# A change to a kernel

A Trainium2 kernel in Tile for eight cores. Each change is traced through the code before it is run; then its result is given, and at the end why.

## The inputs

From the reference program:

~~~python
kernel_name = 'mk_adj_resnorm_d4_adj_r2_9e31ba'
~~~

The reference program's inputs, by name, type and shape, before any split over the cores:

~~~text
x: bfloat16 [4096, 64]
adj: bfloat16 [4096, 4096]
L0_gnn_W: bfloat16 [64, 64]
L0_gnn_b: bfloat16 [64]
L1_gnn_W: bfloat16 [64, 64]
L1_gnn_att_self: bfloat16 [8, 8]
L1_gnn_att_neigh: bfloat16 [8, 8]
L1_gnn_bias: bfloat16 [8, 8]
L2_gnn_weight: bfloat16 [4, 64, 64]
~~~

## The kernel

This version passes the check below.

~~~python
from concourse import mybir, bass
BF = mybir.dt.bfloat16
F32 = mybir.dt.float32
AF = mybir.ActivationFunctionType
ALU = mybir.AluOpType
AX = mybir.AxisListType
ET = mybir.EngineType
CORES = [list(range(8))]
RCL = 1.0e13
N_ACT, N_POOL = 100, 40
EVACS = {2 * k + 1: (3 + (k + 1) // 2, (k + 1) % 2) for k in range(9)}
DMA_JT = [jt for jt in range(3, 32) if jt % 4 != 1]
FILL_AHEAD, ADD_AHEAD = 7, 4
EARLY = {jt: 1 for jt in DMA_JT if jt < 8}
BIG = 1.0e30
N_SAFE = 30.0
def input_shard_spec():
    return {"x": (("core_a", "core_b", "hbm"), None)}
def plan_units():
    plan, a_done, p_done = [], 0, 0
    for jt in range(32):
        a_want = 4 if jt < 4 or jt > 30 else 16 + (N_ACT - 20) * (jt - 3) / 27 - a_done
        n_act = max(0, min(4, round(a_want)))
        a_done += n_act
        p_want = N_POOL * min(1.0, (jt + 1.5) / 28) - p_done
        n_pool = max(0, min(4, round(p_want))) if jt < 29 else 0
        p1 = min(n_pool, 4 - n_act)
        p0 = 0 if jt in DMA_JT else n_pool - p1
        p_done += p0 + p1
        plan.append((n_act, p0, p1))
    return plan
def kernel(tc, ins, outs):
    nc = tc.nc
    x, adj, out = ins["x"], ins["adj"], outs[0]
    V, S, G, T, SP = nc.vector, nc.scalar, nc.gpsimd, nc.tensor, nc.sync
    with tc.sbuf_pool(name="big", bufs=1) as big, tc.sbuf_pool(name="small", bufs=1) as sm, \
         tc.psum_pool(name="pa", bufs=1) as psa, tc.psum_pool(name="pb", bufs=5) as psb, \
         tc.manual_schedule(engines={ET.PE, ET.DVE, ET.Activation, ET.Pool, ET.SP}):
        wf_cm = tc.sbuf_pool(name="wf", bufs=1)
        wfp = wf_cm.__enter__()
        acp_cm = tc.sbuf_pool(name="acp", bufs=1)
        acp = acp_cm.__enter__()
        S.preload_act_table_set("natural_log_exp_and_others")
        a_n = [big.tile([128, 4, 512], BF, name=f"a_n{R}") for R in range(8)]
        at = [big.tile([128, 4, 512], BF, name=f"at{R}") for R in range(8)]
        ac = [acp.tile([128, 4, 512], BF, name=f"ac{R}") for R in range(8)]
        pid = SP.partition_id()
        adjc = adj[:, bass.ds(pid * 512, 512)].rearrange("(r p t) j -> p r t j", p=128, t=4)
        adjr = adj[bass.ds(pid * 512, 512), :].rearrange("(p t) j -> p t j", t=4)
        xb0 = sm.tile([128, 4, 64], BF, name="xb0")
        S.dma_start(out=xb0[:], in_=x[:, :].rearrange("(p t) f -> p t f", t=4))
        w0 = sm.tile([64, 64], BF, name="w0")
        S.dma_start(out=w0[:], in_=ins["L0_gnn_W"][:, :])
        w1 = sm.tile([64, 80], BF, name="w1")
        S.dma_start(out=w1[:, 0:64], in_=ins["L1_gnn_W"][:, :])
        for R in range(8):
            SP.dma_start(out=ac[R][:], in_=adjc[:, R, :, :])
        for R in range(2):
            SP.dma_start(out=a_n[R][:], in_=adjr[:, :, R * 512:(R + 1) * 512])
        asn = sm.tile([64, 2], BF, name="asn")
        G.dma_start(out=asn[:, 0:1], in_=ins["L1_gnn_att_self"][:, :].rearrange("h d -> (h d)").unsqueeze(1))
        G.dma_start(out=asn[:, 1:2], in_=ins["L1_gnn_att_neigh"][:, :].rearrange("h d -> (h d)").unsqueeze(1))
        b0 = sm.tile([128, 64], BF, name="b0")
        G.dma_start(out=b0[:], in_=ins["L0_gnn_b"][:].unsqueeze(0).to_broadcast((128, 64)))
        b1 = sm.tile([1, 64], BF, name="b1")
        G.dma_start(out=b1[:], in_=ins["L1_gnn_bias"][:, :].rearrange("h d -> (h d)").unsqueeze(0))
        w2 = sm.tile([128, 4, 64], BF, name="w2")
        for half in range(2):
            G.dma_start(out=w2[64 * half:64 * half + 64, :, :], in_=ins["L2_gnn_weight"][:, :, :].rearrange("k i o -> i k o"))
        ident = sm.tile([128, 128], BF, name="ident")
        V.memset(ident[:], 1.0)
        hm = sm.tile([64, 8], F32, name="hm")
        V.memset(hm[:], 1.0)
        G.affine_select(out=ident[:], in_=ident[:], pattern=[[-1, 128]], compare_op=ALU.is_equal, fill=0.0, base=0, channel_multiplier=1)
        G.affine_select(out=hm[:], in_=hm[:], pattern=[[-8, 8]], compare_op=ALU.is_ge, fill=0.0, base=0, channel_multiplier=1)
        G.affine_select(out=hm[:], in_=hm[:], pattern=[[8, 8]], compare_op=ALU.is_ge, fill=0.0, base=7, channel_multiplier=-1)
        eps = sm.tile([128, 1], F32, name="eps")
        V.memset(eps[:], 1e-5)
        nbig = sm.tile([128, 1], F32, name="nbig")
        V.memset(nbig[:], -BIG)
        ones = sm.tile([128, 128], BF, name="ones")
        V.memset(ones[:], 1.0)
        zeros = sm.tile([128, 512], BF, name="zeros")
        V.memset(zeros[:], 0.0)
        sel = sm.tile([128, 4, 9], BF, name="sel")
        V.tensor_copy(out=sel[:], in_=ident[:].rearrange("p (q e) -> p q e", q=4)[:, :, 0:9])
        xwf = sm.tile([128, 4, 64], F32, name="xwf")
        xg = [[sm.tile([128, 8, 2, 64], BF, name=f"xg{i}{hf}") for hf in range(2)] for i in range(3)]
        xo = sm.tile([128, 8, 4, 64], BF, name="xo")
        gth = sm.tile([128, 8, 4, 8], BF, name="gth")
        gv = sm.tile([128, 8, 4, 145], BF, name="gv")
        def half(tl, hf):
            return tl[:, 2 * hf:2 * hf + 2, :]
        pools = [sm]
        def small(name, shape, dt=F32):
            return pools[-1].tile(shape, dt, name=name)
        wcount = [0]
        def warm(n):
            if n <= 0:
                return
            wcount[0] += 1
            pw = psb.tile([128, 512], F32, name="pt")
            for _ in range(n):
                T.matmul(pw[:], lhsT=ident[:], rhs=zeros[:], start=True, stop=True)
        def ln_stats(xin, st, mv):
            for t in range(4):
                V.bn_stats(out=st[:, t, :], in_=xin[:, t, :])
            for t in range(4):
                V.bn_aggr(out=mv[:, t, :], in_=st[:, t, :])
        def ln_rstd(mv, rs):
            S.activation(out=rs[:], in_=mv[:, :, 1], func=AF.Ln, bias=eps[:])
            S.activation(out=rs[:], in_=rs[:], func=AF.Exp, scale=-0.5)
        def ln_apply(xin, mean, rs, o, hf):
            for t in (2 * hf, 2 * hf + 1):
                V.tensor_scalar(out=o[:, t, :], in0=xin[:, t, :], scalar1=mean(t), scalar2=rs[:, t:t + 1], op0=ALU.subtract, op1=ALU.mult)
        shared = [gth[:], gv[:], xo[:]] + [g[:] for pair in xg for g in pair]
        with tc.collective(replica_groups=CORES, shared_outs=shared, sems=15) as cc:
            sems = list(cc.sems)
            def ag(o, i):
                s = sems.pop()
                inc = cc.remote_dma_broadcast_einops(o, i, remote_sem=s, repeat="R P T F -> S P R T F")
                cc.wait_inc(s, inc, acquire=[o])
            pwt = psa.tile([64, 64], BF, name="b0")
            T.transpose(pwt[:], w1[:, 0:64], ident[0:64, 0:64])
            wt = small("wt", [64, 64], BF)
            V.tensor_copy(out=wt[:], in_=pwt[:])
            pxt = psa.tile([64, 512], BF, name="b0")
            for t in range(4):
                T.transpose(pxt[:, t * 128:(t + 1) * 128], xb0[:, t, :], ident[:])
            xt0 = small("xt0", [64, 512], BF)
            V.tensor_copy(out=xt0[:], in_=pxt[:])
            pxw = psa.tile([128, 4, 64], F32, name="b1")
            for t in range(4):
                T.matmul(pxw[:, t, :], lhsT=xt0[:, t * 128:(t + 1) * 128], rhs=w0[:], start=True, stop=True)
            V.tensor_copy(out=xwf[:], in_=pxw[:])
            asel = small("asel", [64, 16], BF)
            V.tensor_tensor(out=asel[:, 0:8], in0=hm[:], in1=asn[:, 0:1].to_broadcast((64, 8)), op=ALU.mult)
            V.tensor_tensor(out=asel[:, 8:16], in0=hm[:], in1=asn[:, 1:2].to_broadcast((64, 8)), op=ALU.mult)
            pwa = psa.tile([64, 16], F32, name="b1")
            T.matmul(pwa[:], lhsT=wt[:], rhs=asel[:], start=True, stop=True)
            V.tensor_copy(out=w1[:, 64:80], in_=pwa[:])
            wrep = small("wrep", [64, 8, 128], BF)
            V.tensor_copy(out=wrep[:], in_=w1[:, 64:72].unsqueeze(2).to_broadcast((64, 8, 128)))
            b1x = small("b1x", [1, 4, 80], BF)
            V.memset(b1x[:], 0.0)
            V.tensor_copy(out=b1x[:, :, 0:64], in_=b1[:].unsqueeze(1).to_broadcast((1, 4, 64)))
            wc01 = small("wc01", [128, 64], BF)
            V.tensor_copy(out=wc01[0:64, :], in_=w2[0:64, 0, :])
            V.tensor_tensor(out=wc01[64:128, :], in0=w2[64:128, 1, :], in1=w2[64:128, 3, :], op=ALU.subtract)
            wc3 = small("wc3", [128, 64], BF)
            V.tensor_scalar(out=wc3[:], in0=w2[:, 3, :], scalar1=2.0, scalar2=None, op0=ALU.mult)
            pdeg = psa.tile([128, 4], F32, name="b2")
            T.matmul(pdeg[:], lhsT=ident[:], rhs=zeros[:, 0:4], start=True, stop=False, skip_group_check=True)
            for R in range(8):
                for u in range(4):
                    for t in range(4):
                        T.matmul(pdeg[:, t:t + 1], lhsT=ac[R][:, u, t::4], rhs=ones[:, 0:1], start=False, stop=R == 7 and u == 3, skip_group_check=True)
            deg = small("deg", [128, 4])
            msk = small("msk", [128, 4])
            dinv = small("dinv", [128, 4])
            zb = small("zb", [128, 4, 64], BF)
            V.tensor_scalar(out=deg[:], in0=pdeg[:], scalar1=1.0, scalar2=1e-18, op0=ALU.add, op1=ALU.max)
            V.tensor_scalar(out=msk[:], in0=pdeg[:], scalar1=-1.0, scalar2=None, op0=ALU.is_gt)
            S.activation(out=deg[:], in_=deg[:], func=AF.Ln)
            S.activation(out=deg[:], in_=deg[:], func=AF.Exp, scale=-0.5)
            V.tensor_tensor(out=xwf[:], in0=xwf[:], in1=msk[:].unsqueeze(2).to_broadcast((128, 4, 64)), op=ALU.mult)
            for hf in range(2):
                V.tensor_tensor(out=half(zb, hf), in0=half(xwf, hf), in1=deg[:, 2 * hf:2 * hf + 2].unsqueeze(2).to_broadcast((128, 2, 64)), op=ALU.mult)
                ag(xg[0][hf][:], half(zb, hf))
            V.tensor_tensor(out=dinv[:], in0=deg[:], in1=msk[:], op=ALU.mult)
            V.tensor_copy(out=a_n[2][:, 0, 0:1], in_=zb[:, 2, 0:1])
            for R in range(2, 8):
                SP.dma_start(out=a_n[R][:], in_=adjr[:, :, R * 512:(R + 1) * 512])
            def transposes(R, engs):
                for h2 in range(2):
                    pt = psb.tile([128, 2, 512], BF, name="pt")
                    for u in range(2):
                        for t in range(4):
                            T.transpose(pt[:, u, t * 128:(t + 1) * 128], a_n[R][:, t, 2 * h2 + u::4], ident[:])
                    if engs[h2] == "v":
                        V.tensor_copy(out=at[R][:, 2 * h2:2 * h2 + 2, :], in_=pt[:])
                    else:
                        S.copy(out=at[R][:, 2 * h2:2 * h2 + 2, :], in_=pt[:])
            for R in range(2):
                transposes(R, "va")
            wtiles = {}
            def new_fill(jt):
                wtiles[jt, 0] = wfp.tile([128, 4, 512], BF, name="wf", bufs=9)
                return wtiles[jt, 0]
            def minus_big(eng, jt, w, q):
                if eng is V:
                    V.tensor_scalar(out=w[:, q, :], in0=at[jt // 4][:, jt % 4, :], scalar1=1.0, scalar2=BIG, op0=ALU.subtract, op1=ALU.mult)
                else:
                    S.activation(out=w[:, q, :], in_=at[jt // 4][:, jt % 4, :], func=AF.Identity, scale=BIG, bias=nbig[:])
            for jt, by_act in EARLY.items():
                w = new_fill(jt)
                for q in range(4):
                    minus_big(S if q < by_act else V, jt, w, q)
            psum0 = [psa.tile([128, 2, 64], F32, name=f"b{1 + k}") for k in range(2)]
            for k in range(2):
                T.matmul(psum0[k][:].rearrange("p t f -> p (t f)"), lhsT=ident[:], rhs=half(zb, k).rearrange("p t f -> p (t f)"), start=True, stop=False, skip_group_check=True)
            for hf in range(2):
                for t in range(4):
                    for R in range(8):
                        for u in range(2):
                            T.matmul(psum0[t // 2][:, t % 2, :], lhsT=ac[R][:, 2 * hf + u, t::4], rhs=xg[0][hf][:, R, u, :], start=False, stop=hf == 1 and R == 7 and u == 1, skip_group_check=True)
            acp_cm.__exit__(None, None, None)
            h0 = small("h0", [128, 4, 64])
            x1b = small("x1b", [128, 4, 64], BF)
            x1f = small("x1f", [128, 4, 64])
            st0, mv0, rs0 = small("st0", [128, 4, 6]), small("mv0", [128, 4, 2]), small("rs0", [128, 4])
            def tr_half(R, h2, eng):
                pt = psb.tile([128, 2, 512], BF, name="pt")
                for u in range(2):
                    for t in range(4):
                        T.transpose(pt[:, u, t * 128:(t + 1) * 128], a_n[R][:, t, 2 * h2 + u::4], ident[:])
                (V.tensor_copy if eng == "v" else S.copy)(out=at[R][:, 2 * h2:2 * h2 + 2, :], in_=pt[:])
            for hf in range(2):
                V.tensor_tensor(out=half(h0, hf), in0=psum0[hf][:], in1=dinv[:, 2 * hf:2 * hf + 2].unsqueeze(2).to_broadcast((128, 2, 64)), op=ALU.mult)
                if hf:
                    V.bn_aggr(out=mv0[:, 0, :], in_=st0[:, 0, :])
                V.tensor_tensor(out=half(h0, hf), in0=half(h0, hf), in1=b0[:].unsqueeze(1).to_broadcast((128, 2, 64)), op=ALU.add)
                if hf:
                    V.bn_aggr(out=mv0[:, 1, :], in_=st0[:, 1, :])
                V.scalar_tensor_tensor(out=half(h0, hf), in0=half(h0, hf), scalar=0.0, in1=half(xb0, hf), op0=ALU.max, op1=ALU.add)
                for t in (2 * hf, 2 * hf + 1):
                    V.bn_stats(out=st0[:, t, :], in_=h0[:, t, :])
            for t in (2, 3):
                V.bn_aggr(out=mv0[:, t, :], in_=st0[:, t, :])
            tr_half(2, 0, "a")
            ln_rstd(mv0, rs0)
            tr_half(2, 1, "a")
            tr_half(3, 0, "a")
            acc = [psa.tile([128, 512], F32, name=("b0", "b1")[g]) for g in range(2)]
            for g in range(2):
                T.matmul(acc[g][:], lhsT=ident[:], rhs=zeros[:], start=True, stop=False, skip_group_check=True)
            po = psa.tile([128, 4, 72], F32, name="b2")
            T.matmul(po[:].rearrange("p t f -> p (t f)"), lhsT=ident[:], rhs=zeros[:, 0:288], start=True, stop=False, skip_group_check=True)
            pxt1 = psb.tile([64, 512], BF, name="pt")
            xt1 = small("xt1", [64, 512], BF)
            pf = psb.tile([128, 4, 80], F32, name="pt")
            T.matmul(pf[:].rearrange("p t f -> p (t f)"), lhsT=ones[0:1, :], rhs=b1x[:].rearrange("p t f -> p (t f)"), start=True, stop=False, skip_group_check=True)
            for hf in range(2):
                ln_apply(h0, lambda t: mv0[:, t, 0:1], rs0, x1b, hf)
                for t in (2 * hf, 2 * hf + 1):
                    T.transpose(pxt1[:, t * 128:(t + 1) * 128], x1b[:, t, :], ident[:])
            for hf in range(2):
                V.tensor_copy(out=xt1[:, 256 * hf:256 * hf + 256], in_=pxt1[:, 256 * hf:256 * hf + 256])
                for t in (2 * hf, 2 * hf + 1):
                    T.matmul(pf[:, t, :], lhsT=xt1[:, t * 128:(t + 1) * 128], rhs=w1[:], start=False, stop=True, skip_group_check=True)
            beta, rr, thf = small("beta", [128, 4, 8]), small("rr", [128, 4, 8]), small("thf", [128, 4, 8])
            payt = small("payt", [128, 4, 8], BF)
            payv = small("payv", [128, 4, 145], BF)
            ag(xo[:], x1b[:])
            S.activation(out=thf[:], in_=pf[:, :, 72:80], func=AF.Exp, scale=-0.8)
            S.activation(out=beta[:], in_=pf[:, :, 72:80], func=AF.Exp)
            S.activation(out=rr[:], in_=pf[:, :, 64:72], func=AF.Exp, scale=0.8)
            V.tensor_scalar(out=payt[:], in0=thf[:], scalar1=-1.0, scalar2=None, op0=ALU.mult)
            ag(gth[:], payt[:])
            diag = small("diag", [128, 4, 4, 128], BF)
            def make_diag(k):
                if k >= 2:
                    G.tensor_tensor(out=diag[:, :, k, :], in0=ident[:].unsqueeze(1).to_broadcast((128, 4, 128)), in1=rr[:, :, 4 + k:5 + k].to_broadcast((128, 4, 128)), op=ALU.mult)
                    return
                for t in range(4):
                    V.tensor_scalar(out=diag[:, t, k, :], in0=ident[:], scalar1=rr[:, t, 4 + k:5 + k], scalar2=None, op0=ALU.mult)
            rb = [sm.tile([128, 4, 512], BF, name=f"rb{g}") for g in range(2)]
            def rb_pe(g, q):
                pr = psb.tile([128, 512], F32, name="pt")
                T.matmul(pr[:], lhsT=wrep[:, 4 * g + q, :], rhs=xt1[:], start=True, stop=True)
                S.activation(out=rb[g][:, q, :], in_=pr[:], func=AF.Exp, scale=0.8)
            def rb_clamp(g):
                V.tensor_scalar(out=rb[g][:], in0=rb[g][:], scalar1=RCL, scalar2=1.0 / RCL, op0=ALU.min, op1=ALU.max)
            for q in range(4):
                rb_pe(0, q)
            for q in range(4):
                rb_pe(1, q)
            payV = payv[:, :, 0:72].rearrange("p t (h e) -> p t h e", e=9)
            payD = payv[:, :, 72:144].rearrange("p t (h e) -> p t h e", e=9)
            fv = pf[:, :, 0:64].rearrange("p t (h d) -> p t h d", d=8)
            V.tensor_tensor(out=payV[:, :, :, 0:8], in0=fv, in1=beta[:].unsqueeze(3).to_broadcast((128, 4, 8, 8)), op=ALU.mult)
            V.tensor_copy(out=payV[:, :, :, 8], in_=beta[:])
            V.tensor_scalar(out=rr[:], in0=rr[:], scalar1=RCL, scalar2=1.0 / RCL, op0=ALU.min, op1=ALU.max)
            make_diag(0)
            make_diag(1)
            big_n, flag = small("big_n", [128, 4, 8]), small("flag", [1, 1], mybir.dt.int32)
            flag_p = small("flag_p", [128, 1], BF)
            S.activation(out=big_n[:], in_=pf[:, :, 72:80], func=AF.Square)
            V.tensor_reduce(out=payv[:, :, 144], in_=big_n[:], axis=AX.X, op=ALU.max)
            G.tensor_tensor(out=payD, in0=payV, in1=thf[:].unsqueeze(3).to_broadcast((128, 4, 8, 9)), op=ALU.mult)
            ag(gv[:], payv[:])
            make_diag(2)
            make_diag(3)
            rb_clamp(0)
            wk_cm = tc.sbuf_pool(name="work", bufs=1)
            wk = wk_cm.__enter__()
            gthv = gth[:].rearrange("p r t h -> p (r t) h")
            def dve_ts(jt, g, qs):
                w = wtiles[jt, g]
                for q in qs:
                    src = w if g == 0 and jt in DMA_JT else rb[g]
                    V.tensor_scalar(out=w[:, q, :], in0=src[:, q, :], scalar1=gthv[:, jt, 4 * g + q:4 * g + q + 1], scalar2=0.0, op0=ALU.add, op1=ALU.max)
            def mask(jt, g, npool, n):
                w = wtiles[jt, g]
                a = at[jt // 4][:, jt % 4, :].unsqueeze(1)
                if npool:
                    G.tensor_tensor(out=w[:, 0:npool, :], in0=w[:, 0:npool, :], in1=a.to_broadcast((128, npool, 512)), op=ALU.mult)
                if n > npool:
                    V.tensor_tensor(out=w[:, npool:n, :], in0=w[:, npool:n, :], in1=a.to_broadcast((128, n - npool, 512)), op=ALU.mult)
            def act_unit(jt, k):
                pd = psb.tile([128, 512], F32, name="pt")
                for t in range(4):
                    T.matmul(pd[:, t * 128:(t + 1) * 128], lhsT=a_n[jt // 4][:, t, jt % 4::4], rhs=diag[:, t, k, :], start=True, stop=True)
                S.activation(out=wtiles[jt, 1][:, k, :], in_=pd[:], func=AF.Relu, bias=gthv[:, jt, 4 + k:5 + k])
            def final(jt, g):
                w = wtiles[jt, g]
                for q in range(4):
                    h = 4 * g + q
                    T.matmul(acc[g][32 * q:32 * q + 9, :], lhsT=gv[:, jt // 4, jt % 4, 9 * h:9 * h + 9], rhs=w[:, q, :], start=False, stop=False, skip_group_check=True, tile_position=(0, 32 * q))
            def delta(jt):
                for t in range(4):
                    T.matmul(po[:, t, :], lhsT=at[jt // 4][:, jt % 4, t * 128:(t + 1) * 128], rhs=gv[:, jt // 4, jt % 4, 72:144], start=False, stop=False, skip_group_check=True)
            def fill(jt):
                w = new_fill(jt)
                minus_big(V, jt, w, 0)
                SP.dma_start(out=w[:, 1:4, :], in_=w[:, 0:1, :].to_broadcast((128, 3, 512)))
            def add(jt):
                G.dma_start(out=wtiles[jt, 0][:], in_=rb[0][:], accum_op=ALU.add)
            def exact_attention():
                with tc.sbuf_pool(name="exact", bufs=1) as ex:
                    w1n = ex.tile([64, 8, 128], BF, name="w1n")
                    V.tensor_copy(out=w1n[:], in_=w1[:, 72:80].unsqueeze(2).to_broadcast((64, 8, 128)))
                    xat = ex.tile([64, 8, 512], BF, name="xat")
                    fj, nj = ex.tile([128, 8, 4, 8, 9], BF, name="fj"), ex.tile([128, 8, 4, 8], F32, name="nj")
                    V.memset(fj[:], 1.0)
                    bias = b1x[:].rearrange("p t f -> p (t f)")
                    def project(lhs):
                        pn = psb.tile([128, 4, 80], F32, name="pt")
                        T.matmul(pn[:].rearrange("p t f -> p (t f)"), lhsT=ones[0:1, :], rhs=bias, start=True, stop=False, skip_group_check=True)
                        for t in range(4):
                            T.matmul(pn[:, t, :], lhsT=lhs[:, t * 128:(t + 1) * 128], rhs=w1[:], start=False, stop=True, skip_group_check=True)
                        return pn
                    for R in range(8):
                        px = psb.tile([64, 512], BF, name="pt")
                        for t in range(4):
                            T.transpose(px[:, t * 128:(t + 1) * 128], xo[:, R, t, :], ident[:])
                        V.tensor_copy(out=xat[:, R, :], in_=px[:])
                        pn = project(xat[:, R, :])
                        for t in range(4):
                            V.tensor_copy(out=fj[:, R, t, :, 0:8], in_=pn[:, t, 0:64].rearrange("p (h d) -> p h d", d=8))
                        V.tensor_copy(out=nj[:, R, :, :], in_=pn[:, :, 72:80])
                    own = ex.tile([128, 4, 8], F32, name="own")
                    V.tensor_copy(out=own[:], in_=project(xt1)[:, :, 64:72])
                    mx = ex.tile([128, 4, 8, 8], F32, name="mx")
                    nrep = ex.tile([128, 8, 512], F32, name="nrep")
                    neg = ex.tile([128, 4, 512], F32, name="neg")
                    val = ex.tile([128, 512], F32, name="val")
                    for R in range(8):
                        for h in range(8):
                            pr = psb.tile([128, 512], F32, name="pt")
                            T.matmul(pr[:], lhsT=w1n[:, h, :], rhs=xat[:, R, :], start=True, stop=True)
                            S.copy(out=nrep[:, h, :], in_=pr[:])
                        V.tensor_scalar(out=neg[:].rearrange("p t (u c) -> p t u c", u=4), in0=a_n[R][:].rearrange("p t (c u) -> p t u c", u=4), scalar1=1.0, scalar2=1.0e10, op0=ALU.subtract, op1=ALU.mult)
                        for t in range(4):
                            for h in range(8):
                                V.tensor_tensor(out=val[:], in0=nrep[:, h, :], in1=neg[:, t, :], op=ALU.add)
                                V.tensor_reduce(out=mx[:, t, h, R:R + 1], in_=val[:], axis=AX.X, op=ALU.max)
                    m = ex.tile([128, 4, 8], F32, name="m")
                    V.tensor_reduce(out=m[:], in_=mx[:], axis=AX.X, op=ALU.max)
                    V.tensor_tensor(out=m[:], in0=m[:], in1=own[:], op=ALU.add)
                    V.scalar_tensor_tensor(out=m[:], in0=m[:], scalar=0.2, in1=m[:], op0=ALU.mult, op1=ALU.max)
                    srep, mrep = nrep, ex.tile([128, 8, 512], F32, name="mrep")
                    dm = ex.tile([128, 128], BF, name="dm")
                    for h in range(8):
                        pr = psb.tile([128, 512], F32, name="pt")
                        T.matmul(pr[:], lhsT=wrep[:, h, :], rhs=xt1[:], start=True, stop=True)
                        S.copy(out=srep[:, h, :], in_=pr[:])
                        pm = psb.tile([128, 512], F32, name="pt")
                        for t in range(4):
                            V.tensor_scalar(out=dm[:], in0=ident[:], scalar1=m[:, t, h:h + 1], scalar2=None, op0=ALU.mult)
                            T.matmul(pm[:, t * 128:(t + 1) * 128], lhsT=ones[:], rhs=dm[:], start=True, stop=True)
                        S.copy(out=mrep[:, h, :], in_=pm[:])
                    wx = ex.tile([128, 512], BF, name="wx")
                    T.matmul(po[:].rearrange("p t f -> p (t f)"), lhsT=ident[:], rhs=zeros[:, 0:288], start=True, stop=False, skip_group_check=True)
                    for R in range(8):
                        V.tensor_scalar(out=neg[:], in0=at[R][:], scalar1=1.0, scalar2=1.0e10, op0=ALU.subtract, op1=ALU.mult)
                        for u in range(4):
                            for h in range(8):
                                V.tensor_scalar(out=val[:], in0=srep[:, h, :], scalar1=nj[:, R, u, h:h + 1], scalar2=None, op0=ALU.add)
                                V.scalar_tensor_tensor(out=val[:], in0=val[:], scalar=0.2, in1=val[:], op0=ALU.mult, op1=ALU.max)
                                V.tensor_tensor(out=val[:], in0=val[:], in1=mrep[:, h, :], op=ALU.subtract)
                                V.tensor_tensor(out=val[:], in0=val[:], in1=neg[:, u, :], op=ALU.add)
                                S.activation(out=wx[:], in_=val[:], func=AF.Exp)
                                for t in range(4):
                                    T.matmul(po[:, t, 9 * h:9 * h + 9], lhsT=wx[:, t * 128:(t + 1) * 128], rhs=fj[:, R, u, h, :], start=False, stop=R == 7 and u == 3, skip_group_check=True)
            plan = plan_units()
            todo, ready, deltas = [], [], list(range(32))
            for jt in range(FILL_AHEAD):
                if jt in DMA_JT and jt not in EARLY:
                    fill(jt)
            for jt in range(ADD_AHEAD):
                if jt in DMA_JT:
                    add(jt)
            for jt in range(32):
                n_act, p0, p1 = plan[jt]
                if jt + ADD_AHEAD in DMA_JT:
                    add(jt + ADD_AHEAD)
                ev = None
                if jt in EVACS:
                    R, h2 = EVACS[jt]
                    ev = psb.tile([128, 2, 512], BF, name="pt")
                    for u in range(2):
                        for t in range(4):
                            T.transpose(ev[:, u, t * 128:(t + 1) * 128], a_n[R][:, t, 2 * h2 + u::4], ident[:])
                for g in range(2):
                    if (jt, g) not in wtiles:
                        wtiles[jt, g] = wk.tile([128, 4, 512], BF, name=f"w{g}", bufs=4 + 2 * g)
                for k in range(4 - n_act, 4):
                    act_unit(jt, k)
                dma = jt in DMA_JT
                new = [] if dma else [(jt, 0, p0, 4)]
                if jt + FILL_AHEAD in DMA_JT and jt + FILL_AHEAD not in EARLY:
                    fill(jt + FILL_AHEAD)
                dve_ts(jt, 0, range(4))
                if jt == 0:
                    rb_clamp(1)
                if jt == 14:
                    V.tensor_reduce(out=flag_p[:], in_=gv[:, :, :, 144], axis=AX.XY, op=ALU.max)
                    V.tensor_scalar(out=flag_p[:], in0=flag_p[:], scalar1=-1.0, scalar2=None, op0=ALU.is_gt)
                    pfl = psb.tile([1, 1], F32, name="pt")
                    T.matmul(pfl[:], lhsT=flag_p[:], rhs=ones[:, 0:1], start=True, stop=True)
                    V.tensor_scalar(out=flag[:], in0=pfl[:], scalar1=0.0, scalar2=None, op0=ALU.is_gt)
                if dma:
                    ready.append((jt, 0))
                if n_act < 4:
                    dve_ts(jt, 1, range(4 - n_act))
                    new.append((jt, 1, p1, 4 - n_act))
                else:
                    ready.append((jt, 1))
                if ev is not None:
                    V.tensor_copy(out=at[R][:, 2 * h2:2 * h2 + 2, :], in_=ev[:])
                for args in todo:
                    mask(*args)
                    ready.append(args[:2])
                todo = new
                if jt % 2 == 1:
                    while ready and ready[0][0] <= jt - (3 if jt < 31 else 2):
                        final(*ready.pop(0))
                    while deltas and deltas[0] <= (jt - 1 if jt < 27 else jt + 2):
                        delta(deltas.pop(0))
            for t in range(4):
                G.tensor_scalar(out=x1f[:, t, :], in0=h0[:, t, :], scalar1=mv0[:, t, 0:1], scalar2=rs0[:, t:t + 1], op0=ALU.subtract, op1=ALU.mult)
            for args in todo:
                mask(*args)
                ready.append(args[:2])
            for d in deltas:
                delta(d)
            for args in ready:
                final(*args)
            wk_cm.__exit__(None, None, None)
            wf_cm.__exit__(None, None, None)
            tail_cm = tc.sbuf_pool(name="tail", bufs=1)
            pools.append(tail_cm.__enter__())
            accs = [[small(f"accs{g}{hf}", [128, 256], BF) for hf in range(2)] for g in range(2)]
            h1 = small("h1", [128, 4, 64])
            x2f, x2b = small("x2f", [128, 4, 64]), small("x2b", [128, 4, 64], BF)
            st1, mv1, rs1 = small("st1", [128, 4, 6]), small("mv1", [128, 4, 2]), small("rs1", [128, 4])
            rden = small("rden", [128, 4, 8])
            for hf in range(2):
                (V.tensor_copy if hf == 0 else S.copy)(out=accs[0][hf][:], in_=acc[0][:, 256 * hf:256 * hf + 256])
            for hf in range(2):
                (V.tensor_copy if hf == 0 else S.copy)(out=accs[1][hf][:], in_=acc[1][:, 256 * hf:256 * hf + 256])
            for hf in range(2):
                for t in range(2):
                    for g in range(2):
                        T.matmul(po[:, 2 * hf + t, 36 * g:36 * g + 36], lhsT=accs[g][hf][:, t * 128:(t + 1) * 128], rhs=sel[:].rearrange("p q e -> p (q e)"), start=False, stop=True, skip_group_check=True)
            unsafe = nc.values_load(flag[0:1, 0:1], engines=[ET.PE, ET.DVE, ET.Activation, ET.Pool], min_val=0, max_val=1)
            with tc.If(unsafe > 0):
                exact_attention()
            warm(12)
            for k in range(3):
                for hf in range(2):
                    ts = slice(2 * hf, 2 * hf + 2)
                    pov = po[:, ts, :].rearrange("p t (h e) -> p t h e", e=9)
                    if k == 0:
                        V.reciprocal(out=rden[:, ts, :], in_=pov[:, :, :, 8])
                    elif k == 1:
                        V.tensor_tensor(out=half(h1, hf).rearrange("p t (h d) -> p t h d", d=8), in0=pov[:, :, :, 0:8], in1=rden[:, ts, :].unsqueeze(3).to_broadcast((128, 2, 8, 8)), op=ALU.mult)
                    else:
                        V.scalar_tensor_tensor(out=half(h1, hf), in0=half(h1, hf), scalar=0.0, in1=half(x1f, hf), op0=ALU.max, op1=ALU.add)
            ln_stats(h1, st1, mv1)
            ln_rstd(mv1, rs1)
            for hf in range(2):
                ln_apply(h1, lambda t: mv1[:, t, 0:1], rs1, x2b, hf)
                ag(xg[1][hf][:], half(x2b, hf))
            def spmm(src, names=("pt", "pt")):
                pa = [(psb if n == "pt" else psa).tile([128, 2, 64], F32, name=n) for n in names]
                for k in range(2):
                    T.matmul(pa[k][:].rearrange("p t f -> p (t f)"), lhsT=ident[:], rhs=zeros[:, 0:128], start=True, stop=False, skip_group_check=True)
                for hf in range(2):
                    for t in range(4):
                        for R in range(8):
                            for u in range(2):
                                T.matmul(pa[t // 2][:, t % 2, :], lhsT=at[R][:, 2 * hf + u, t * 128:(t + 1) * 128], rhs=src[hf][:, R, u, :], start=False, stop=hf == 1 and R == 7 and u == 1, skip_group_check=True)
                return pa
            pout = [psa.tile([128, 2, 64], F32, name=f"b{k}") for k in range(2)]
            for k in range(2):
                T.matmul(pout[k][:].rearrange("p t f -> p (t f)"), lhsT=ident[:], rhs=zeros[:, 0:128], start=True, stop=False, skip_group_check=True)
            for hf in range(2):
                ln_apply(h1, lambda t: mv1[:, t, 0:1], rs1, x2f, hf)
            c01 = small("c01", [128, 4, 128], BF)
            V.tensor_copy(out=c01[:, :, 0:64], in_=x2b[:])
            pa = spmm(xg[1])
            t1b = small("t1b", [128, 4, 64], BF)
            for hf in range(2):
                V.tensor_copy(out=half(t1b, hf), in_=pa[hf][:])
                ag(xg[2][hf][:], half(t1b, hf))
            V.tensor_copy(out=c01[:, :, 64:128], in_=t1b[:])
            pc = psb.tile([128, 512], BF, name="pt")
            for t in range(4):
                T.transpose(pc[:, t * 128:(t + 1) * 128], c01[:, t, :], ident[:])
            c01t = small("c01t", [128, 512], BF)
            S.copy(out=c01t[:], in_=pc[:])
            pa = spmm(xg[2])
            t2b = small("t2b", [128, 4, 64], BF)
            for hf in range(2):
                V.scalar_tensor_tensor(out=half(t2b, hf), in0=pa[hf][:], scalar=2.0, in1=half(x2f, hf), op0=ALU.mult, op1=ALU.subtract)
                ag(xg[0][hf][:], half(t2b, hf))
            for t in range(4):
                T.matmul(pout[t // 2][:, t % 2, :], lhsT=c01t[:, t * 128:(t + 1) * 128], rhs=wc01[:], start=False, stop=False, skip_group_check=True)
            pc2 = psb.tile([64, 512], BF, name="pt")
            for t in range(4):
                T.transpose(pc2[:, t * 128:(t + 1) * 128], t2b[:, t, :], ident[:])
            t2t = small("t2t", [64, 512], BF)
            S.copy(out=t2t[:], in_=pc2[:])
            for t in range(4):
                T.matmul(pout[t // 2][:, t % 2, :], lhsT=t2t[:, t * 128:(t + 1) * 128], rhs=w2[0:64, 2, :], start=False, stop=False, skip_group_check=True)
            pT = [psb.tile([128, 256], F32, name="pt") for k in range(2)]
            for hf in range(2):
                for k in range(2):
                    for R in range(8):
                        for u in range(2):
                            T.matmul(pT[k][64 * u:64 * u + 64, :], lhsT=xg[0][hf][:, R, u, :], rhs=at[R][:, 2 * hf + u, 256 * k:256 * k + 256], start=hf == 0 and R == 0, stop=hf == 1 and R == 7)
            t3t = [small(f"t3t{k}", [128, 256], BF) for k in range(2)]
            V.tensor_copy(out=t3t[0][:], in_=pT[0][:])
            S.copy(out=t3t[1][:], in_=pT[1][:])
            for t in range(4):
                T.matmul(pout[t // 2][:, t % 2, :], lhsT=t3t[t // 2][:, (t % 2) * 128:(t % 2 + 1) * 128], rhs=wc3[:], start=False, stop=True, skip_group_check=True)
            warm(14)
            h2, x3f, x3b = small("h2", [128, 4, 64]), small("x3f", [128, 4, 64]), small("x3b", [128, 4, 64], BF)
            st2, mv2, rs2 = small("st2", [128, 4, 6]), small("mv2", [128, 4, 2]), small("rs2", [128, 4])
            for hf in range(2):
                V.tensor_tensor(out=half(h2, hf), in0=pout[hf][:], in1=half(x2f, hf), op=ALU.add)
                for t in (2 * hf, 2 * hf + 1):
                    V.bn_stats(out=st2[:, t, :], in_=h2[:, t, :])
                for t in (2 * hf, 2 * hf + 1):
                    V.bn_aggr(out=mv2[:, t, :], in_=st2[:, t, :])
            ln_rstd(mv2, rs2)
            for hf in range(2):
                ln_apply(h2, lambda t: mv2[:, t, 0:1], rs2, x3b, hf)
                ag(xg[1][hf][:], half(x3b, hf))
            for hf in range(2):
                ln_apply(h2, lambda t: mv2[:, t, 0:1], rs2, x3f, hf)
            y = small("y", [128, 4, 64])
            V.tensor_scalar(out=y[:], in0=x3f[:], scalar1=0.9, scalar2=1.0, op0=ALU.mult, op1=ALU.add)
            st3, mv3, rs3 = small("st3", [128, 4, 6]), small("mv3", [128, 4, 2]), small("rs3", [128, 4])
            ln_stats(y, st3, mv3)
            ln_rstd(mv3, rs3)
            pa = spmm(xg[1])
            pr = small("pr", [128, 4, 64])
            outer, mean = small("outer", [128, 4]), small("mean", [128, 4])
            ob = small("ob", [128, 4, 64], BF)
            for hf in range(2):
                ts = slice(2 * hf, 2 * hf + 2)
                for t in (2 * hf, 2 * hf + 1):
                    V.tensor_tensor_reduce(out=pr[:, t, :], in0=pa[hf][:, t % 2, :], in1=x3f[:, t, :], scale=1.0, scalar=0.0, op0=ALU.mult, op1=ALU.add, accum_out=outer[:, t:t + 1])
                V.scalar_tensor_tensor(out=mean[:, ts], in0=outer[:, ts], scalar=-0.01, in1=mv3[:, ts, 0], op0=ALU.mult, op1=ALU.add)
                V.scalar_tensor_tensor(out=mean[:, ts], in0=outer[:, ts], scalar=0.01, in1=mean[:, ts], op0=ALU.mult, op1=ALU.add)
                ln_apply(y, lambda t: mean[:, t:t + 1], rs3, ob, hf)
                ag(xo[:, :, ts, :], half(ob, hf))
        SP.dma_start(out=out[:, :].rearrange("(r p t) f -> p r (t f)", p=128, t=4), in_=xo[:].rearrange("p r t f -> p r (t f)"))
        tail_cm.__exit__(None, None, None)
~~~

## The check

Each version is built for the chip and then run in the instruction-level simulator with its race detector on. The run must end, and the outputs must be finite and agree with the reference within bounds. A version can fail by a data race, a semaphore race, a deadlock, NaN or inf, wrong values, a read of memory that it has not written, or a refusal by the build. The simulator fills memory that was never written with NaN and refuses most reads of bytes that still belong to an earlier tile. Tile gives a tile its slot at its first write; tiles of one tag take their slots in the order in which the code first writes them, while other ready work may be reordered; a deadlock over slots is found when the kernel is built. The race detector takes semaphore waits and drains, with what follows from them, as order. Queue order serves between TensorE's matmuls and transposes, except in the row-tile case below; on another engine it does not order a compute instruction's write after an earlier compute instruction's read, whatever the distance. It also counts as data races, when nothing orders them, two engines on one PSUM bank and 32-partition quadrant, reads included; two matmuls from different row tiles of one tiling mode into one bank and quadrant; and two Pool instructions in which different Q7 cores both read or both write the same 16 partitions, the cores being counted from each operand's start partition. A wait on an engine's compute instruction covers its earlier compute instructions. Most reads of SBUF or PSUM bytes last written under another tensor's name are refused, padding included.

## Change 1, to the kernel above

~~~diff
--- before.py
+++ after.py
@@ -510,6 +510,8 @@
                 ln_apply(h1, lambda t: mv1[:, t, 0:1], rs1, x2f, hf)
             c01 = small("c01", [128, 4, 128], BF)
             V.tensor_copy(out=c01[:, :, 0:64], in_=x2b[:])
+            x1_seen = small("x1_seen", [128, 1], BF)
+            G.tensor_copy(out=x1_seen[:], in_=xo[:, 7, 3, 63:64])
             pa = spmm(xg[1])
             t1b = small("t1b", [128, 4, 64], BF)
             for hf in range(2):
~~~

### Trace

1. The diff has one hunk, after the `c01` copy and before `pa = spmm(xg[1])`. It adds tile `x1_seen`, [128, 1] BF, through `small`, so from the `tail` pool under its own tag. It also adds `G.tensor_copy(out=x1_seen[:], in_=xo[:, 7, 3, 63:64])`, a Pool read of the last element of `xo` in all 128 partitions. No PSUM bank, matmul, or explicit semaphore line changes.

2. Legality and space. Both operands lie in SBUF, so the Pool ban on PSUM does not apply. `xo` is [128, 8, 4, 64]; indices 7, 3 and 63 are the last legal ones, at element 7*256 + 3*64 + 63 = 2047 of 2048. The bf16 byte offset is 4094, a multiple of 2. `x1_seen` needs 2 bytes per partition before padding, in a pool opened after `work` and `wf` were closed. No bounds or dtype fault appears.

3. Is `xo` written before this read? `ag(xo[:], x1b[:])` fills R = 0..7, t = 0..3, f = 0..63, and `cc.wait_inc(s, inc, acquire=[o])` acquires the whole tile. The read follows that acquire in program order and depends on it. Element 2047 comes from core 7's x1 under the name `xo`. No unwritten read results.

4. Values. `x1_seen` has no reader in the printed code. `c01`, `t1b`, `x3b` and `ob` are computed as before, so finite wrong values cannot come through this tile itself.

5. Neighbours on Pool. The preceding explicit Pool work is the four `G.tensor_scalar` writes of `x1f` and the register load for the `If`. The new copy starts partitions 0..127 on both operands, so each Q7 core keeps its own 16 partitions; no cross-core pair arises. No explicit `G.` instruction follows in the tail.

6. Who writes `xo` next? At the end, `ag(xo[:, :, ts, :], half(ob, hf))` runs for hf = 0 and 1. With hf = 1, `ts` is 2:4, so the t = 3 block is overwritten, and slot R = 7 is written by core 7 into every core. The byte read on core 0, for example, is therefore rewritten by core 7's remote DMA.

7. Does anything order core 0's Pool read before core 7's write? Core 7's last `ag` needs its `ob`, from `pa = spmm(xg[1])`, which needs core 0's `x3b` broadcast. So core 0's read must precede one of core 0's sends through a wait. Candidates are the `t1b`, `t2b` and `x3b` sends. Their inputs come from V.tensor_copy, V.scalar_tensor_tensor and `ln_apply` on V, fed by PE and `at`. None takes `x1_seen` or waits for the copy's result.

8. Can the local WAR dependency close it? Core 0's own `ag(xo...)` names `xo` as destination, so Tile can make core 0's send wait for core 0's Pool read. That gates core 0's broadcast only. Core 7's send waits on core 7's Pool read, not on core 0's. The gap stays for the seven remote writers.

9. Can Pool queue order close it? Even if the remote DMAs are issued from Pool, position behind the copy is not completion: the Trainium skill's GPSIMD page says completion gates what waits on the instruction's semaphore and does not hold back the next Pool instruction. A wait on some later Pool compute instruction would cover the copy; which engine carries `wait_inc` is left out of the printed lines, so that cover is not shown.

10. Comparison with the earlier uses. The `exact_attention` reads of `xo` are by PE transposes that lead through `xat`, `po`, `rden`, `h1` and `x2b` to a send, so peers cannot overwrite before they finish. Reads of `xg[1]` lead through `pa` to `t1b` likewise, and those of `xg[0]` through `psum0`. The new read is the only one of a reused shared buffer whose result leads to no send.

11. Deadlock. The copy waits on an old acquire and a free tail slot. No cycle forms.

12. Weighing. Space, initialisation, values and deadlock close. The open item is the Pool read of `xo[:, 7, 3, 63]` against core 7's remote write from the hf = 1 final gather, with no printed wait chain between them. The forecast is a data race, with the unseen engine of `wait_inc` as the main uncertainty.

Verdict before the run: it fails with a data race (chance of passing: 32 in 100).

### Result

The version failed with a data race.

~~~text
concourse.bass_interp.WorkerRaceCondition: Worker process crashed during simulation: 1 (exit code 1), 2 (exit code 1), 3 (exit code 1), 4 (exit code 1), 5 (exit code 1), 6 (exit code 1), 7 (exit code 1)
Worker 1 raised bass_rust.RaceCondition: Multi-core race on xo_191: prior op issued by core 0, current op issued by core 7 (detected on core 0)
WRITE(xo_191) without proper synchronization with prior op READ(xo_191) which is core 0 Pool instruction #76, but this WRITE is only synchronized with core 0 Pool instructions through #75.
Prior Instruction I-5504 :  PL TensorCopy wait:S[collective_12_88]>=16 out=[dt.bfloat16@x1_seen_5503_set:[[1, 128], [1, 1]]] in=[dt.bfloat16@xo_191_set+2047:[[2048, 128], [1, 1]]]  update:S[Pool_88]++1 layer=timed_kernel
Current Instruction I-6090 :  PL RemoteDMABroadcastHostgenTriggerAnt wait:S[Pool_88]>=43 out=[dt.bfloat16@xo_191_set+128:[[2048, 128], [256, 8], [1, 128]]] in=[dt.bfloat16@ob_6075_set+128:[[256, 128], [1, 128]]] contiguous_bytes=256 remote_sem=101 remote_sem_name=collective_0_88 local_sem_update=SyncUpdate(sync_type='semaphore', id=139, ant_name='DMAHOSTGEN3_88', update_mode='sem-add-imm', update_value=16, update_reg=None) src_stride_d=0 src_stride_i=262144 src_stride_j=0 dst_stride_s=512 dst_stride_i=262144 dst_stride_j=0 dim_i=128 dim_j=1 dst_shared=False cce=0 cce_dtype=0 replica_group_size [cut]
Prior Instruction Traceback:
File "kernel.py", line 514, in kernel
G.tensor_copy(out=x1_seen[:], in_=xo[:, 7, 3, 63:64])
Current Instruction Traceback:
File "kernel.py", line 582, in kernel
ag(xo[:, :, ts, :], half(ob, hf))
File "kernel.py", line 121, in ag
inc = cc.remote_dma_broadcast_einops(o, i, remote_sem=s, repeat="R P T F -> S P R T F")
~~~

## Trying a fix

Step 7 found this fault: core 7's write I-6090 to xo_191 is ordered after core 0's Pool instructions only through #75, while the read I-5504, the x1_seen copy, is #76. A repair can put that copy before a later core 0 send; t1b is the first.

~~~diff
--- before.py
+++ after.py
@@ -515,4 +515,5 @@
             pa = spmm(xg[1])
             t1b = small("t1b", [128, 4, 64], BF)
+            V.tensor_copy(out=t1b[:, 0, 0:1], in_=x1_seen[:])
             for hf in range(2):
                 V.tensor_copy(out=half(t1b, hf), in_=pa[hf][:])
~~~

The Vector copy must wait for the Pool copy that writes x1_seen. The t1b sends wait for later Vector copies, which covers it, and core 7's final send depends on those sends through xg[2], t2b and x3b. The hf = 0 copy overwrites the borrowed element before it is sent, so values stay. Deadlock is unlikely, since the Pool copy waits only on an old gather. The remaining risk is how Tile keeps the two Vector writes of t1b in order. Chance of passing: 93 in 100.

The patched version passed the check.

The pass confirms that Vector's wait for the Pool copy closes the fault and that Tile keeps the two Vector writes of `t1b` in order; the patched version was not run on a chip. It cures the fault: every core's `t1b` sends now stand behind its own read. The change stays whole. Given up is the freedom of the Vector `t1b` copies to run before the Pool copy ends. The same tie could be made at `t2b` or `x3b`, whose sends core 7's last send also depends on.

## Why change 1 failed

The rule that decides the case is the check's: semaphore waits and drains, with what follows from them, count as order, and queue order on an engine other than TensorE does not order a write after an earlier compute instruction's read. Core 0's later Pool triggers on which core 7's last send depends stand behind the copy only in that order, and `wait_inc` by default executes nothing. Before the change the reads of `xo` ahead of the last gathers were those of `exact_attention`, whose results lead to a send. No version was run on a chip, so whether the write would ever overtake the read there is not shown; the patch adds a wait that orders them.

The trace in hindsight. Steps 7 and 8 decided it: no send takes `x1_seen`, and the local dependency holds only each core's own send. Step 8 is false in "the seven remote writers": only core 7 writes slot R = 7, as step 6 says, so one writer rewrites that element on seven other cores.

Step 10 is false in "the only one of a reused shared buffer whose result leads to no send": the final `SP.dma_start` also reads `xo` and leads to no send, though nothing rewrites it afterwards.

Step 9 left open "which engine carries `wait_inc`"; by default none does, so no cover comes from it, and step 12's main uncertainty falls away. The message shows the trigger on Pool and the acquire at `collective_12_88>=16`, as step 3 assumed. No second fault was named, and the patched version passed.

To carry over. When a compute read is added of a shared gather buffer that peers rewrite later, check that some later send of the reading core waits, directly or through other engines, on a compute instruction or drain of that engine at or after the read, and that the peers rewriting the buffer depend on that send; a local dependency or queue position does not order the peers.
